# A change to a kernel

A Trainium2 kernel in raw Bass. Each change is traced through the code before it is run; then its result is given, and at the end why.

## The inputs

From the reference program:

~~~python
kernel_name = 'mk_conv_preact_d2_conv_nchw128_1a9ae1'
~~~

The reference program's inputs, by name, type and shape:

~~~text
x: float32 [16, 128, 64, 64]
L0_conv_g_pos: float32 [3, 128, 128, 3, 3]
L0_conv_g_neg: float32 [3, 128, 128, 3, 3]
L0_conv_bias: float32 [128]
L0_conv_input_factor: float32 []
L0_conv_output_factor: float32 []
L1_conv_Wq: float32 [64, 128]
L1_conv_Wk: float32 [64, 128]
L1_conv_Wv: float32 [64, 128]
L1_conv_B: float32 [64, 64]
L1_conv_Wm: float32 [128, 64]
~~~

## The kernel

This version passes the check below. Parts that the changes do not touch are left out, as marked.

~~~python
from contextlib import ExitStack
import concourse.bass as bass
from concourse import mybir
ALU = mybir.AluOpType
ACT = mybir.ActivationFunctionType
F32 = mybir.dt.float32
F16 = mybir.dt.float16
I16 = mybir.dt.int16
P = 128
B, H, W = 16, 64, 64
NP = 3
IC = 64
GROUP = 4
EPS = 1e-5
ROWS = 16
NG = H // ROWS
PX = ROWS * W
HALF = PX // 2
TILES = ROWS // 4
HPX = 2 * PX
HALVES = 2
STEPS = HALVES * NP
SLOTS = 6 * STEPS
FIRST = 22
CYCLE = 9
RING = 4
# ... lines 27 to 55 left out
WSCALE = 64.0
STEP = 2.0 ** -8
CSCALE = 4.0
PRODUCTS = 6
KAPPA = C * 0.01 / STEP / CSCALE
CLIP = 16.0 / STEP
ROOT = (KAPPA * ALPHA) ** 0.5
def conv_layers_kernel(nc, x, g_pos, g_neg, bias, in_factor, out_factor, Wq, Wk, Wv, Bm, Wm, out):
    x_v = x.rearrange("b c h w -> c b (h w)")
    out_v = out.rearrange("b c h w -> c b (h w)")
    gp_v = g_pos.rearrange("i o c y x -> o i (c y x)")
    gn_v = g_neg.rearrange("i o c y x -> o i (c y x)")
    ctx = ExitStack()
    with ctx:
        def sb(name, shape, dt=F32):
            return ctx.enter_context(nc.sbuf_tensor(name, shape, dt))
        def sem(name):
            return ctx.enter_context(nc.semaphore(name))
        xr = [sb(f"xr{i}", [P, H * W]) for i in range(RING)]
        f = sb("f", [P, H + 2, W])
        T = sb("T", [P, 2, 3, H // 4, 2, W], F16)
        shared = sb("shared", [P, NP * 4 * 3 * P + 4 * 3 * P])
        y2 = [shared[:, k * PX:(k + 1) * PX] for k in range(2)]
        second = [shared[:, 4 * PX + k * HALF:4 * PX + (k + 1) * HALF] for k in range(4)]
        t32 = sb("t32", [P, 3, TILES, 2, W])
        WH = sb("WH", [P, NP, 3, PRODUCTS, P], F16)
        WL = sb("WL", [P, NP, 3, PRODUCTS, P], F16)
        q16 = [sb(f"q16{i}", [P, PX], I16) for i in range(2)]
        m2 = sb("m2", [P, 2, HALF])
        duo = sb("duo", [P, 3, HALF])
        duo_flat = duo[:, :, :].rearrange("p a n -> p (a n)")
        delta = duo_flat[:, 0:PX].rearrange("p (t k c) -> p t k c", k=4, c=W)
        ab = duo_flat[:, PX:PX + HALF].rearrange("p (t e c) -> p t e c", e=2, c=W)
        uall = sb("uall", [P, NP, HPX], I16)
        u = [uall[:, i, :] for i in range(NP)]
        junk = sb("junk", [P, PX], F16)
        zf = second[3]
        z32 = sb("z32", [P, PX])
        last_t = T[:, :, :, :, :, :].rearrange("p a b c d e -> p (a b c d e)")
        last_f = f[:, :, :].rearrange("p r w -> p (r w)").bitcast(F16)
        def work(name, dt, size):
            first = sb(name, [P, size], dt) if dt == F16 else second[("ek", "ekv", "rec").index(name)]
            half_words = size * (2 if dt == F32 else 1)
            out = [first[:, :] if dt == F16 else first]
            src, at = (last_f, free_f) if name == "rec" else (last_t, free_t)
            for k in range(1, NG):
                piece = src[:, at[0]:at[0] + half_words]
                out.append(piece.bitcast(F32) if dt == F32 else piece)
                at[0] += half_words
            return out
        free_t, free_f = [0], [0]
        zh = work("zh", F16, PX)
        zl = work("zl", F16, PX)
        ek = work("ek", F32, HALF)
        ekv = work("ekv", F32, HALF)
        rec = work("rec", F32, HALF)
        def two(name, shape):
            return [sb(f"{name}{i}", shape) for i in range(2)]
        shift = two("shift", [P, 1])
        moments = [sb(f"moments{i}", [P, 2, NG]) for i in range(2)]
# ... lines 116 to 121 stand in the diff
        gv = two("gv", [P, 1])
        rs = two("rs", [P, 1])
        sc1 = sb("sc1", [P, 1])
        bi1 = sb("bi1", [P, 1])
        bi2 = sb("bi2", [P, 1])
        wqkv = [sb(f"wqkv{i}", [P, 3 * IC], F16) for i in range(2)]
        eb2 = sb("eb2", [P, P])
        wmf = sb("wmf", [P, P])
        ident = sb("ident", [P, P])
        gsum = sb("gsum", [P, P])
        mask = sb("mask", [P, GROUP])
        mask_made = sem("mask_made")
        mhalf = sb("mhalf", [P, 1])
        bcol = sb("bcol", [P, 1])
        inf = sb("inf", [P, 1])
        outf = sb("outf", [P, 1])
        fin = sb("fin", [P, 1])
        CK = P * 9
        gp = xr[2][:, 0:NP * CK]
        gn = xr[3][:, 0:NP * CK]
        U = shared[:, 0:NP * 4 * 3 * P].rearrange("p (i j y c) -> p i j y c", i=NP, j=4, y=3)
        parts = shared[:, NP * 4 * 3 * P:(NP + 1) * 4 * 3 * P].rearrange("p (j y c) -> p j y c", j=4, y=3)
        eye4 = sb("eye4", [P, P])
        wqk_in, wv_in, bm_in, wm_in = (xr[3][:, NP * CK + n * P:NP * CK + (n + 1) * P] for n in range(4))
        A = [ctx.enter_context(nc.psum_tensor(f"A{i}", [P, 2, HALF], F32)) for i in range(2)]
        low_pair = ctx.enter_context(nc.psum_tensor("B", [P, 2, HALF], F32))
        last_pair = ctx.enter_context(nc.psum_tensor("L", [P, 2, HALF], F32))
        L = [last_pair[:, i, :] for i in range(2)]
        banks = [[t[:, 0, :], t[:, 1, :]] for t in (last_pair, A[0], A[1], low_pair)]
        QUART = HALF // 2
        sums = [[t[:, :, at:at + QUART] for at in (0, QUART)] for t in (last_pair, A[0], A[1], low_pair)]
        def by_half(t):
            return t.rearrange("p (r n) -> p r n", n=QUART)
        loaded = [sem(f"loaded{g}") for g in range(NG)]
        stored = [sem(f"stored{g}") for g in range(NG)]
        g_loaded = [sem(f"g_loaded{i}") for i in range(NP)]
        small_loaded = sem("small_loaded")
        factors_loaded = sem("factors_loaded")
        pads_zero = sem("pads_zero")
# ... lines 161 to 172 stand in the diff
        small_turned = sem("small_turned")
        small_high = sem("small_high")
        small_done = sem("small_done")
        low_ready = sem("low_ready")
        mid_ready = sem("mid_ready")
        plus_made = sem("plus_made")
        minus_made = sem("minus_made")
        inner_made = sem("inner_made")
        m2_copied = sem("m2_copied")
        mid_mixed = sem("mid_mixed")
        conv_ready = sem("conv_ready")
        rounded = sem("rounded")
        doubled = sem("doubled")
        clipped = sem("clipped")
        clipped_last = sem("clipped_last")
        summed = sem("summed")
        combined = sem("combined")
# ... lines 190 to 200 left out
        stats_in = [sem("stats_in0"), sem("stats_in1")]
        shifted = [sem("shifted0"), sem("shifted1")]
        passed = [sem("passed0"), sem("passed1")]
# ... lines 204 to 235 left out
        def waits_apart(eng, *waits):
            values = [v if isinstance(v, int) else eng.to_reg(v) for _, v in waits]
            eng.wait_ge(consts_made, 1)
# ... lines 239 to 244 left out
        def tap_weights(i):
            return gp[:, i * CK:(i + 1) * CK].rearrange("p (c y x) -> p x y c", y=3, x=3)
# ... lines 247 to 274 left out
                for k in range(RING):
                    phase(p + k, (2 + k) % RING, (True, True, True, True))
            phase(B - 2, (B - 2) % RING, (True, True, True, True))
            phase(B - 1, (B - 1) % RING, (True, True, True, False))
            phase(B, B % RING, (True, True, False, False))
        @block.sync
        def _(sp):
            def load(image, m, g):
                cols = slice(g * PX, (g + 1) * PX)
                sp.dma_start(xr[m][:, cols].rearrange("p (a n) -> p a n", a=1),
                             x_v[:, bass.ds(image, 1), cols]).then_inc(loaded[g], 16)
            def store(image, m, k):
                if isinstance(image, int) and image == B - 1:
                    sp.wait_ge(second_done, k + 1)
                else:
                    sp.wait_ge(y_added[k % 2], nth(image, 32, 16 * (k // 2) + 15))
                cols = slice(k * PX, (k + 1) * PX)
# ... lines 292 to 304 stand in the diff
            sp.dma_start(wqk_in[IC:P, :], Wk).then_inc(small_loaded, 16)
            sp.dma_start(wv_in[0:IC, :], Wv).then_inc(small_loaded, 16)
            sp.wait_ge(zeroed, 1)
            sp.dma_start(bm_in[0:IC, 0:IC], Bm).then_inc(small_loaded, 16)
            sp.dma_start(bm_in[IC:P, IC:P], Bm).then_inc(small_loaded, 16)
            sp.dma_start(wm_in[:, 0:IC], Wm).then_inc(small_loaded, 16)
            sp.dma_start(wm_in[:, IC:P], Wm).then_inc(small_loaded, 16)
            for g in range(NG):
                sp.wait_ge(stats_in[0], g + 1)
                load(1, 1, g)
            def phase(p, m, images):
                prev2, prev, cur, nxt = images
                if prev2:
                    for k in range(1, NG):
                        store(p - 2, (m + 2) % RING, k)
                if isinstance(p, int) and p == 0:
# ... lines 321 to 328 stand in the diff
                        sp.wait_ge(stats_in[0], nth(p + 1, NG, g))
                        if prev2:
                            sp.wait_ge(stored[g], nth(p, 16, 15, 2))
                        load(p + 2, (m + 2) % RING, g)
                if prev and cur:
                    store(p - 1, (m + 3) % RING, 0)
                if not cur:
                    for k in range(NG):
                        store(p - 1, (m + 3) % RING, k)
            phases(sp, phase)
            for k in range(NG):
                sp.wait_ge(stored[k], 16 * B)
        @block.tensor
        def _(pe):
            def turn_weights(i, y):
                if y == 0:
                    pe.wait_ge(sums_made, i + 1)
                d = tap_weights(i)
# ... lines 347 to 350 left out
                for j in range(PRODUCTS):
                    src = d[:, 0 if j == 0 else 2, y, :] if j in (0, 5) else U[:, i, j - 1, y, :]
                    last = nc.tensor.matmul(bank[:, j * P:(j + 1) * P], src,
# ... lines 354 to 374 left out
            def middle(p, parity, n, j, images):
                prev2, prev, cur, nxt = images
                h, i = divmod(n, NP)
                if j == 2:
                    if i == 0:
                        pe.wait_ge(th_ready, nth(p, NP * NG, NP * (2 * h + 2) - 1))
# ... lines 381 to 397 left out
            def outer(p, parity, n, j):
                h, i = divmod(n, NP)
# ... lines 400 to 408 left out
            def project(bank, cols, w, parts=range(3), crossed=False):
                high, low = (t[:, cols * IC:(cols + 1) * IC] for t in wqkv)
                for m in parts:
                    lhsT, rhs = ((high, zh[w]), (low, zh[w]), (high, zl[w]))[m]
                    for h in range(2):
                        src = rhs[:, h * HALF:(h + 1) * HALF]
                        out = bank[h * IC:(h + 1) * IC, :]
                        if crossed:
                            src = rhs.rearrange("p (r c n) -> p c r n", r=2, n=QUART)[:, h]
                            out = by_half(out)
                        last = nc.tensor.matmul(out, lhsT, src, start=m == 0, stop=m == 2, skip_group_check=True)
# ... lines 420 to 438 left out
            def numerator_denominator(image, k, w):
                waits_apart(pe, (ekv_ready, nth(image, NG, k)))
                for out, src in zip(sums[w], (ek[w], ekv[w])):
                    for c in range(2):
                        for r in range(2):
                            rows = slice(r * IC, (r + 1) * IC)
                            last = nc.tensor.matmul(out[c * IC:(c + 1) * IC, r, :], eb2[rows, rows],
                                                    src[rows, c * QUART:(c + 1) * QUART], start=True, stop=True)
# ... lines 447 to 450 left out
            def mix(image, k, w):
                pe.wait_ge(o_ready, nth(image, NG, k))
                for h in range(2):
                    half = slice(h * IC, (h + 1) * IC)
                    last = nc.tensor.matmul(banks[w][h], wmf[half, :], rec[w][half, :], start=True, stop=True)
                last.then_inc(mix_ready, 1)
            def second_layer(image, c):
                k, at = divmod(c, CYCLE)
                if at == L2_PE[0]:
                    keys_values(image, k, 0)
                if at == L2_PE[1]:
                    numerator_denominator(image, k, 0)
                if at == L2_PE[2]:
                    queries(image, k, 0)
                if at == L2_PE[3]:
# ... lines 466 to 504 left out
            pe.wait_ge(consts_made, 1)
# ... lines 506 to 510 left out
        def _(act):
            def high_weights(i):
                for y in range(3):
                    n = 3 * i + y
                    act.wait_ge(w_turned, n + 1)
                    nc.scalar.copy(WH[:, i, y, :, :].rearrange("p j o -> p (j o)"), turned(n)).then_inc(w_high, 1)
            def small_weights():
                act.wait_ge(small_turned, 1)
                nc.scalar.activation(wqkv[0][:, :], L[0][:, 0:3 * IC], ACT.Identity, scale=WSCALE)
                nc.scalar.activation(wmf[:, :], L[1][:, P:2 * P], ACT.Identity, scale=WSCALE).then_inc(small_high, 1)
# ... lines 521 to 524 left out
            def level(image, m, q):
                if q == 0:
                    act.wait_ge(scale_ready, nth(image, 1, 0))
                b = q % 2
                if not (isinstance(image, int) and image == 0 and q < 2):
                    act.wait_ge(f_ready, nth(image, NG, q - 2))
                nc.scalar.activation(q16[b][:, :], xr[m][:, q * PX:(q + 1) * PX], ACT.Identity,
                                     bias=bi1[:, :], scale=sc1[:, :]).then_inc(leveled, 1)
            def cubic(image, q):
                b = q % 2
                act.wait_ge(quantised, nth(image, NG, q))
                if not (isinstance(image, int) and image == 0):
                    act.wait_ge(t_ready, nth(image, NG, min(q + 1, NG - 1), 1))
                nc.scalar.activation(f_rows(q), integers(q), ACT.Square, scale=ROOT
                                     ).then_inc(squared, 1)
            def rows_high(image, parity, g):
                act.wait_ge(t_ready, nth(image, NG, g))
                if not (isinstance(image, int) and image == 0):
                    act.wait_ge(conv_ready, nth(image, STEPS, NP * (g // 2 + 1) - 1, 1))
# ... lines 544 to 549 stand in the diff
                        act.wait_ge(spread[which], nth(image, 1, 0, 1))
                    nc.scalar.activation(shift[which][:, :], src[:, 0:1], ACT.Identity, scale=-1.0
                                         ).then_inc(shifted[which], 1)
                    act.wait_ge(shifted[which], nth(image, 1, 0))
                if before:
                    act.wait_ge(stats_in[before[0]], nth(before[1], NG, before[2]))
                for k, func in enumerate((ACT.Identity, ACT.Square)):
                    if k:
                        act.wait_ge(passed[which], nth(image, NG, q))
                    nc.scalar.activation(junk[:, :], src[:, q * PX:(q + 1) * PX], func, bias=shift[which][:, :],
                                         accum_out=moments[which][:, k, q:q + 1]
                                         ).then_inc(stats_in[which] if k else passed[which], 1)
            def stats_x(image, m, q, before):
                act.wait_ge(loaded[q], nth(image, 16, 15))
                channel_stats(0, xr[m], image, q, before)
            def stats_x1(image, m, q, before):
                act.wait_ge(first_done, nth(image, HALVES, q // 2))
                channel_stats(1, xr[m], image, q, before)
# ... lines 568 to 572 left out
            def adc_round(p, n, first):
                h, i = divmod(n, NP)
# ... lines 575 to 579 left out
            def double(p, h):
                act.wait_ge(rounded, nth(p, STEPS, NP * h))
                act.wait_ge(inner_made, nth(p, STEPS, NP * h))
                nc.scalar.activation(u[0], u[0], ACT.Identity, scale=2.0).then_inc(doubled, 1)
            def add_bias(p, m, h):
                xh = xr[m][:, h * HPX:(h + 1) * HPX]
                nc.scalar.activation(xh, xh, ACT.Identity, bias=bcol[:, :]).then_inc(biased, 1)
            def z_high(image, m, k, w):
                if k == 0:
                    act.wait_ge(z_scale, nth(image, 1, 0))
                nc.scalar.activation(zh[w], xr[m][:, k * PX:(k + 1) * PX], ACT.Identity,
                                     bias=bi2[:, :], scale=rs[1][:, :]).then_inc(zh_ready, 1)
            def z_split(image, m, k):
# ... lines 593 to 596 left out
                nc.scalar.activation(z32[:, :], xr[m][:, k * PX:(k + 1) * PX], ACT.Identity,
                                     bias=bi2[:, :], scale=rs[1][:, :]).then_inc(z_made, 1)
# ... lines 599 to 602 left out
            def exponent(image, k, w):
                act.wait_ge(kv_ready, nth(image, NG, k))
                nc.scalar.activation(ek[w], banks[w][0], ACT.Exp, scale=1.0 / WSCALE).then_inc(exp_ready, 1)
            def guess(image, k, w):
# ... lines 607 to 609 left out
                nc.scalar.activation(rec[w], ek[w], ACT.Exp, scale=-1.0).then_inc(guess_ready, 1)
            def evict(image, k):
# ... lines 612 to 614 left out
                nc.scalar.activation(y2[k % 2].rearrange("p (r c n) -> p c r n", r=2, n=QUART),
                                     last_pair[:, :, :].rearrange("p c (r n) -> p c r n", r=2), ACT.Identity,
                                     scale=1.0 / WSCALE).then_inc(evicted, 1)
            def second_layer(image, m, c):
                k, at = divmod(c, CYCLE)
                if at == L2_ACT[3]:
                    evict(image, k)
                if at == L2_ACT[0]:
                    exponent(image, k, 0)
                if at == L2_ACT[1]:
                    guess(image, k, 0)
                if at == L2_ACT[2] and k < NG - 1:
                    z_split(image, m, k + 1)
            def phase(p, m, images):
# ... lines 629 to 631 left out
                for slot in range(SLOTS):
# ... lines 633 to 652 left out
                    if first and slot in (3, 9):
                        high_weights(1 + slot // 9)
                    if first and slot == 14:
                        small_weights()
                    if nxt and slot in X_STATS:
                        q = X_STATS.index(slot)
                        stats_x(p + 1, after, q, (0, p + 1, q - 1) if q else (1, p - 1, 1) if prev else (0, p, 3))
# ... lines 660 to 667 left out
                        double(p, DOUBLE.index(slot))
                    if cur and slot in BIAS:
                        add_bias(p, m, BIAS.index(slot))
                    if cur and slot in HIGH[2:]:
                        rows_high(p, m % 2, HIGH.index(slot))
                    if nxt and slot in LEVEL:
                        level(p + 1, after, LEVEL.index(slot))
                    if nxt and slot in SQUARE:
                        cubic(p + 1, SQUARE.index(slot))
                    if nxt and slot in HIGH[:2]:
                        rows_high(p + 1, 1 - m % 2, HIGH.index(slot))
                if not cur and prev:
                    for k in range(NG):
                        z_high(p - 1, before, k, k)
                    for k in range(NG):
                        exponent(p - 1, k, k)
                        if k:
# ... lines 685 to 702 stand in the diff
        @block.vector
        def _(dve):
# ... lines 705 to 720 stand in the diff
                    ).then_inc(parts_made, 1)
                dve.wait_ge(parts_made, made + 3)
# ... lines 723 to 728 stand in the diff
            def low_weights(i, y):
                n = 3 * i + y
                dve.wait_ge(w_high, n + 1)
                nc.vector.scalar_tensor_tensor(out=WL[:, i, y, :, :].rearrange("p j o -> p (j o)"),
                                               in0=turned(n), scalar=1.0,
                                               in1=WH[:, i, y, :, :].rearrange("p j o -> p (j o)"),
                                               op0=ALU.mult, op1=ALU.subtract).then_inc(w_done, 1)
            def small_low():
                dve.wait_ge(b_exp, 2)
                dve.wait_ge(small_high, 1)
                nc.vector.tensor_scalar(fin[:, :], outf[:, :], 2.0 * STEP, None, ALU.mult)
# ... lines 740 to 745 stand in the diff
                dve.wait_ge(passed[which], nth(image, NG, NG - 1))
                nc.vector.tensor_reduce(total[which][:, :], moments[which][:, :, :], mybir.AxisListType.X, ALU.add
                                        ).then_inc(totalled[which], 1)
                dve.wait_ge(totalled[which], nth(image, 1, 0))
                nc.vector.tensor_scalar(mean[which][:, :], total[which][:, 0:1], 1.0 / N, None, ALU.mult
                                        ).then_inc(averaged[which], 1)
                dve.wait_ge(averaged[which], nth(image, 2, 0))
                nc.vector.scalar_tensor_tensor(out=gin[which][:, GROUP:GROUP + 1], in0=total[which][:, 0:1],
                                               scalar=mean[which][:, :], in1=total[which][:, 1:2],
                                               op0=ALU.mult, op1=ALU.subtract)
                nc.vector.tensor_scalar(chan[which][:, :], mean[which][:, :], shift[which][:, :], None, ALU.subtract
                                        ).then_inc(averaged[which], 1)
                dve.wait_ge(averaged[which], nth(image, 2, 1))
                nc.vector.tensor_scalar(gin[which][:, 0:GROUP], mask[:, :], chan[which][:, :], None, ALU.mult
                                        ).then_inc(spread[which], 1)
            def group_moments(which, image):
                sums = low_pair[:, which, :]
                dve.wait_ge(grouped[which], nth(image, 1, 0))
                nc.vector.bn_stats(gst[which][:, :], sums[:, 0:GROUP]).then_inc(gstats[which], 1)
                waits_apart(dve, (gstats[which], nth(image, 1, 0)))
                nc.vector.bn_aggr(gmv[which][:, :], gst[which][:, :]).then_inc(gmean[which], 1)
                dve.wait_ge(gmean[which], nth(image, 1, 0))
                nc.vector.tensor_scalar(gv[which][:, :], sums[:, GROUP:GROUP + 1], -1.0 / (GROUP * H * W),
                                        gmv[which][:, 1:2], ALU.mult, ALU.add).then_inc(gvar[which], 1)
            def quantise(image, q):
                dve.wait_ge(leveled, nth(image, NG, q))
                nc.vector.tensor_scalar(integers(q), q16[q % 2][:, :], LEVELS, -LEVELS, ALU.min, ALU.max
                                        ).then_inc(quantised, 1)
            def cubic_f(image, q):
                dve.wait_ge(squared, nth(image, NG, q))
                nc.vector.scalar_tensor_tensor(out=f_rows(q), in0=f_rows(q), scalar=KAPPA, in1=integers(q),
                                               op0=ALU.add, op1=ALU.mult).then_inc(f_ready, 1)
# ... lines 778 to 782 left out
            def transform(image, g, mixed):
                dve.wait_ge(f_ready, nth(image, NG, min(g + 1, NG - 1)))
                if not (isinstance(image, int) and image == 0 and g == 0):
                    dve.wait_ge(th_ready, nth(image, NP * NG, NP * g - 1))
# ... lines 787 to 789 left out
                at = g * ROWS
                flat = duo_flat[:, 0:PX].rearrange("p (k w) -> p k w", w=W)
                nc.vector.tensor_tensor(flat, f[:, at + 2:at + 2 + ROWS, :], f[:, at:at + ROWS, :], ALU.subtract
                                        ).then_inc(delta_made, 1)
                mid = f[:, at + 1:at + 1 + ROWS, :].rearrange("p (t r) w -> p t (r w)", r=4)
                nc.vector.scalar_tensor_tensor(out=ab.rearrange("p t e w -> p t (e w)"),
                                               in0=mid[:, :, 0:2 * W], scalar=-4.0, in1=mid[:, :, 2 * W:4 * W],
                                               op0=ALU.mult, op1=ALU.add).then_inc(ab_made, 1)
                dve.wait_ge(delta_made, nth(image, NG, g))
                nc.vector.scalar_tensor_tensor(out=t32[:, 0].rearrange("p t e w -> p t (e w)"),
                                               in0=delta[:, :, 0:2].rearrange("p t e w -> p t (e w)"), scalar=-4.0,
                                               in1=delta[:, :, 2:4].rearrange("p t e w -> p t (e w)"),
                                               op0=ALU.mult, op1=ALU.add)
                for e, c in ((0, 2.0), (1, -2.0)):
                    nc.vector.scalar_tensor_tensor(out=t32[:, 1, :, e, :], in0=delta[:, :, 1], scalar=c,
                                                   in1=delta[:, :, 2], op0=ALU.mult, op1=ALU.add)
                dve.wait_ge(ab_made, nth(image, NG, g))
                nc.vector.tensor_tensor(t32[:, 2, :, 0, :], ab[:, :, 1, :], ab[:, :, 0, :], ALU.add)
                nc.vector.tensor_tensor(t32[:, 2, :, 1, :], ab[:, :, 1, :], ab[:, :, 0, :], ALU.subtract
                                        ).then_inc(t_ready, 1)
            def mix_middle(p, n, images):
                prev2, prev, cur, nxt = images
                h, i = divmod(n, NP)
# ... lines 813 to 823 left out
                for g, slot in enumerate(TRANSFORM):
# ... lines 825 to 833 left out
                nc.vector.tensor_tensor(minus, near, m2[:, 0, :], ALU.subtract)
                nc.vector.tensor_tensor(plus, far, m2[:, 1, :], ALU.add).then_inc(plus_made, 1)
                dve.wait_ge(plus_made, nth(p, STEPS, n))
                nc.vector.tensor_tensor(near, near, m2[:, 0, :], ALU.add)
                nc.vector.tensor_tensor(far, far, m2[:, 1, :], ALU.subtract).then_inc(minus_made, 1)
                dve.wait_ge(minus_made, nth(p, STEPS, n))
                nc.vector.scalar_tensor_tensor(out=rows[:, :, 2], in0=tiles(plus), scalar=4.0, in1=tiles(near),
                                               op0=ALU.mult, op1=ALU.add)
                nc.vector.scalar_tensor_tensor(out=rows[:, :, 1], in0=tiles(far), scalar=2.0, in1=tiles(minus),
                                               op0=ALU.mult, op1=ALU.add).then_inc(inner_made, 1)
                dve.wait_ge(inner_made, nth(p, STEPS, n))
                nc.vector.tensor_tensor(near, near, plus, ALU.add)
                nc.vector.scalar_tensor_tensor(out=far, in0=far, scalar=8.0, in1=minus, op0=ALU.mult, op1=ALU.add
                                               ).then_inc(mid_mixed, 1)
            def combine_planes(p, h):
                dve.wait_ge(doubled, nth(p, HALVES, h))
                nc.vector.tensor_scalar(u[0], u[0], 2.0 * CLIP, -2.0 * CLIP, ALU.min, ALU.max).then_inc(clipped, 1)
                dve.wait_ge(rounded, nth(p, STEPS, NP * h + 1))
                dve.wait_ge(inner_made, nth(p, STEPS, NP * h + 1))
                nc.vector.tensor_scalar(u[1], u[1], CLIP, -CLIP, ALU.min, ALU.max).then_inc(clipped, 1)
                dve.wait_ge(clipped, nth(p, 2 * HALVES, 2 * h + 1))
                nc.vector.tensor_tensor(u[1], u[0], u[1], ALU.add).then_inc(summed, 1)
            def first_residual(p, m, h):
                xh = xr[m][:, h * HPX:(h + 1) * HPX]
                dve.wait_ge(rounded, nth(p, STEPS, NP * h + 2))
                dve.wait_ge(inner_made, nth(p, STEPS, NP * h + 2))
# ... lines 860 to 862 left out
                nc.vector.tensor_tensor(u[1], u[1], u[2], ALU.add).then_inc(combined, 1)
                dve.wait_ge(combined, nth(p, HALVES, h))
                dve.wait_ge(biased, nth(p, HALVES, h))
                nc.vector.scalar_tensor_tensor(out=xh, in0=u[1], scalar=fin[:, :], in1=xh, op0=ALU.mult, op1=ALU.add
                                               ).then_inc(first_done, 1)
            def weighted_values(image, k, w):
                dve.wait_ge(exp_ready, nth(image, NG, k))
                nc.vector.scalar_tensor_tensor(out=ekv[w], in0=banks[w][1], scalar=1.0 / WSCALE, in1=ek[w],
                                               op0=ALU.mult, op1=ALU.mult).then_inc(ekv_ready, 1)
            def ratio(image, k, w):
                dve.wait_ge(guess_ready, nth(image, NG, k))
                nc.vector.tensor_tensor(sums[w][0], sums[w][0], by_half(rec[w]), ALU.mult).then_inc(rec_ready, 1)
                dve.wait_ge(rec_ready, nth(image, NG, k))
                nc.vector.scalar_tensor_tensor(out=by_half(rec[w]), in0=sums[w][0], scalar=2.0, in1=by_half(rec[w]),
                                               op0=ALU.subtract, op1=ALU.mult).then_inc(refined, 1)
                dve.wait_ge(refined, nth(image, NG, k))
                nc.vector.tensor_tensor(by_half(rec[w]), sums[w][1], by_half(rec[w]), ALU.mult).then_inc(ratio_ready, 1)
            def gate(image, k, w):
                dve.wait_ge(q_ready, nth(image, NG, k))
                dve.wait_ge(ratio_ready, nth(image, NG, k))
                nc.vector.scalar_tensor_tensor(out=rec[w], in0=banks[w][0], scalar=-1.0 / WSCALE, in1=rec[w],
                                               op0=ALU.mult, op1=ALU.mult).then_inc(o_ready, 1)
            def second_residual(image, m, k, w):
                dve.wait_ge(mix_ready, nth(image, NG, k))
                for h in range(2):
                    xh = xr[m][:, k * PX:(k + 1) * PX].rearrange("p (r c n) -> p c r n", r=2, n=QUART)[:, h]
                    last = nc.vector.scalar_tensor_tensor(out=xh, in0=by_half(banks[w][h]), scalar=1.0 / WSCALE,
                                                          in1=xh, op0=ALU.mult, op1=ALU.add)
                last.then_inc(second_done, 1)
            def last_z_low(image, m, k):
                z32 = (t32[:, :, :, :, :].rearrange("p j t e w -> p (j t e w)")[:, 0:PX],
                       duo_flat[:, 0:PX])[k // 2]
                dve.wait_ge(z_scale, nth(image, 1, 0))
                nc.vector.tensor_scalar(z32, xr[m][:, k * PX:(k + 1) * PX], rs[1][:, :], bi2[:, :],
                                        ALU.mult, ALU.add).then_inc(last_zf, 1)
                dve.wait_ge(last_zf, k // 2 + 1)
                dve.wait_ge(zh_ready, nth(image, NG, k))
                nc.vector.tensor_tensor(zl[k], z32, zh[k], ALU.subtract).then_inc(last_zl, 1)
            def second_layer(image, m, c):
                k, at = divmod(c, CYCLE)
                if at == L2_DVE[0]:
                    weighted_values(image, k, 0)
                if at == L2_DVE[1]:
                    ratio(image, k, 0)
                if at == L2_DVE[2]:
                    gate(image, k, 0)
            def phase(p, m, images):
# ... lines 910 to 912 left out
                for slot in range(SLOTS):
                    n, place = divmod(slot, 6)
                    if first and slot == 0:
                        quantise(0, 3)
                    if first and slot == 1:
                        cubic_f(0, 3)
# ... lines 919 to 952 left out
                    if nxt and slot in QUANTISE:
                        quantise(p + 1, QUANTISE.index(slot))
                    if nxt and slot in CUBIC:
                        cubic_f(p + 1, CUBIC.index(slot))
# ... lines 957 to 959 left out
                    for k in (0, 2):
                        last_z_low(p - 1, before, k)
                    weighted_values(p - 1, 0, 0)
                    weighted_values(p - 1, 1, 1)
                    for k in range(NG):
                        ratio(p - 1, k, k)
                        if k < NG - 2:
                            weighted_values(p - 1, k + 2, k + 2)
                        if k:
                            gate(p - 1, k - 1, k - 1)
                    gate(p - 1, NG - 1, NG - 1)
                    for k in range(NG):
                        second_residual(p - 1, before, k, k)
            nc.vector.memset(bm_in, 0.0).then_inc(zeroed, 1)
            nc.vector.memset(eb2[:, :], 0.0).then_inc(zeroed, 1)
            for r in (0, H + 1):
                nc.vector.memset(f[:, r, :], 0.0).then_inc(pads_zero, 1)
# ... lines 977 to 997 stand in the diff
        @block.gpsimd
        def _(pool):
            c = const_step
            nc.gpsimd.memset(ident[:, :], 0.0).then_inc(c, 1)
            pool.wait_ge(c, 1)
            nc.gpsimd.affine_select(out=ident[:, :], in_=ident[:, :], compare_op=ALU.not_equal, fill=1.0,
                                    base=0, pattern=[[-1, P]], channel_multiplier=1).then_inc(c, 1)
            nc.gpsimd.memset(gsum[:, :], 1.0).then_inc(c, 1)
            pool.wait_ge(c, 2)
            nc.gpsimd.tensor_scalar(eye4[:, :], ident[:, :], CSCALE, None, ALU.mult).then_inc(c, 1)
            gs = gsum[:, :].rearrange("p (b j) -> p b j", j=GROUP)
            pool.wait_ge(c, 4)
            nc.gpsimd.affine_select(out=gs, in_=gs, compare_op=ALU.is_ge, fill=0.0, base=0,
                                    pattern=[[-GROUP, P // GROUP], [0, GROUP]], channel_multiplier=1).then_inc(c, 1)
            pool.wait_ge(c, 5)
            nc.gpsimd.affine_select(out=gs, in_=gs, compare_op=ALU.is_ge, fill=0.0, base=GROUP - 1,
                                    pattern=[[GROUP, P // GROUP], [0, GROUP]], channel_multiplier=-1).then_inc(c, 1)
            pool.wait_ge(c, 6)
            nc.gpsimd.memset(mhalf[:, :], -0.5).then_inc(consts_made, 1)
            pool.wait_ge(consts_made, 1)
            pool.wait_ge(mask_made, 1)
            def weight_difference(i):
                pool.wait_ge(g_loaded[i], 32)
                gi = gp[:, i * CK:(i + 1) * CK]
                nc.gpsimd.tensor_tensor(gi, gi, gn[:, i * CK:(i + 1) * CK], ALU.subtract).then_inc(w_diff, 1)
            def inverse_std(which, image):
                s = pool_step[which]
                waits_apart(pool, (gvar[which], nth(image, 1, 0)))
                nc.gpsimd.tensor_scalar(rs[which][:, :], gv[which][:, :], EPS, None, ALU.add).then_inc(s, 1)
                pool.wait_ge(s, nth(image, 2, 0))
                nc.gpsimd.tensor_tensor(rs[which][:, :], rs[which][:, :], mhalf[:, :], ALU.pow).then_inc(s, 1)
            def scale_x(image):
# ... lines 1030 to 1035 left out
                nc.gpsimd.tensor_tensor(sc1[:, :], rs[0][:, :], inf[:, :], ALU.mult).then_inc(scale_made, 1)
                waits_apart(pool, (scale_made, nth(image, 1, 0)))
                nc.gpsimd.tensor_scalar(bi1[:, :], gmv[0][:, 0:1], sc1[:, :], -1.0, ALU.mult, ALU.mult
                                        ).then_inc(scale_ready, 1)
            def scale_z(image):
                inverse_std(1, image)
                waits_apart(pool, (pool_step[1], nth(image, 2, 1)))
                nc.gpsimd.tensor_scalar(bi2[:, :], gmv[1][:, 0:1], rs[1][:, :], -1.0, ALU.mult, ALU.mult
                                        ).then_inc(z_scale, 1)
            def z_rest(image, k):
                for h in range(2):
                    cols = slice(h * HALF, (h + 1) * HALF)
                    waits_apart(pool, (zh_ready, nth(image, NG, k)))
                    nc.gpsimd.tensor_tensor(zl[0][:, cols], z32[:, cols], zh[0][:, cols], ALU.subtract
                                            ).then_inc(zl_ready, 1)
            def z_low(image, m, k, w):
                for h in range(2):
# ... lines 1053 to 1058 left out
                    nc.gpsimd.tensor_scalar(zf, xr[m][:, c * HALF:(c + 1) * HALF], rs[1][:, :],
                                            bi2[:, :], ALU.mult, ALU.add).then_inc(zf_ready, 1)
                    pool.wait_ge(zf_ready, done + 1)
                    pool.wait_ge(zh_ready, nth(image, NG, k))
                    cols = slice(h * HALF, (h + 1) * HALF)
                    nc.gpsimd.tensor_tensor(zl[w][:, cols], zf, zh[w][:, cols], ALU.subtract
                                            ).then_inc(zl_ready, 1)
            def rows_low(image, parity, g):
                for pair in range(3):
                    waits_apart(pool, (th_ready, nth(image, NP * NG, NP * g + pair)))
                    high, low = (T[:, part, pair, g * TILES:(g + 1) * TILES, :, :]
                                 .rearrange("p t e w -> p (t e w)") for part in range(2))
                    last = nc.gpsimd.tensor_tensor(low, t32[:, pair, :, :, :].rearrange("p t e w -> p (t e w)"),
                                                   high, ALU.subtract)
                last.then_inc(tl_ready, 1)
            def add_mix(image, m, k):
                waits_apart(pool, (evicted, nth(image, NG, k)))
                nc.gpsimd.dma_start(xr[m][:, k * PX:(k + 1) * PX], y2[k % 2], accum_op=ALU.add
                                    ).then_inc(y_added[k % 2], 16)
            def second_layer(image, m, c):
                k, at = divmod(c, CYCLE)
                if at == L2_POOL[0] and k < NG - 1:
                    z_rest(image, k + 1)
                if at == L2_POOL[1]:
                    add_mix(image, m, k)
            def phase(p, m, images):
# ... lines 1085 to 1087 left out
                    late, soon = second_places(p, slot)
                    if prev2:
                        for c in late:
                            second_layer(p - 2, two_before, c)
                    if prev and cur and slot == FIRST - 1:
                        z_rest(p - 1, 0)
                    if prev and cur:
                        for c in soon:
                            second_layer(p - 1, before, c)
                    if cur and slot in LOW[2:]:
                        rows_low(p, m % 2, LOW.index(slot))
                    if nxt and slot in LOW[:2]:
                        rows_low(p + 1, 1 - m % 2, LOW.index(slot))
                    if nxt and slot == X_MOMENTS:
                        scale_x(p + 1)
                    if prev and slot == X1_MOMENTS:
                        scale_z(p - 1)
# ... lines 1105 to 1114 stand in the diff
        "L1_conv_Wq", "L1_conv_Wk", "L1_conv_Wv", "L1_conv_B", "L1_conv_Wm"]
_OUT = ((B, P, H, W), "float32")
def kernel(**inputs):
    import numpy as _np
    import concourse.bacc as _bacc
    from concourse import mybir as _mybir
    from concourse.bass_utils import run_bass_kernel_spmd as _run
    nc = _bacc.Bacc("TRN2", target_bir_lowering=False, num_devices=1)
    arrays, args = {}, []
    for name in _INS:
        a = _np.atleast_1d(_np.ascontiguousarray(inputs[name]))
        arrays[f"in_{name}_dram"] = a
        args.append(nc.dram_tensor(f"in_{name}_dram", a.shape, _mybir.dt.from_np(a.dtype), kind="ExternalInput").ap())
    shape, dtype = _OUT
    args.append(nc.dram_tensor("out_0_dram", shape, _mybir.dt.from_np(_np.dtype(dtype)), kind="ExternalOutput").ap())
    conv_layers_kernel(nc, *args)
    r = _run(nc, [arrays], core_ids=[0])
    return r.results[0]["out_0_dram"]
~~~

## The check

Each version is built for the chip and then run in the instruction-level simulator with its race detector on. The run must end, and the outputs must be finite and agree with the reference within bounds. A version can fail by a data race, a semaphore race, a deadlock, NaN or inf, wrong values, a read of memory that it has not written, or a refusal by the build. The simulator fills memory that was never written with NaN and refuses most reads of bytes that still belong to an earlier tile.

## Change 1, to the kernel above

~~~diff
--- before.py
+++ after.py
@@ -116,6 +116,9 @@
         total = two("total", [P, 2])
         mean = two("mean", [P, 1])
         chan = two("chan", [P, 1])
+        hst = sb("hst", [P, NG, 6])
+        hmv = sb("hmv", [P, 2])
+        hch = sb("hch", [P, 1])
         gin = two("gin", [P, GROUP + 1])
         gst = two("gst", [P, 6])
         gmv = two("gmv", [P, 2])
@@ -161,12 +164,14 @@
         consts_made = sem("consts_made")
         factor_scaled = sem("factor_scaled")
         const_step = sem("const_step")
-        w_diff0 = sem("w_diff0")
         w_diff = sem("w_diff")
         w_turned = sem("w_turned")
         w_high = sem("w_high")
         w_done = sem("w_done")
         parts_made = sem("parts_made")
+        first_parts = sem("first_parts")
+        head_stats = sem("head_stats")
+        head_moments = sem("head_moments")
         sums_made = sem("sums_made")
         zeroed = sem("zeroed")
         b_exp = sem("b_exp")
@@ -292,13 +297,14 @@
                 sp.dma_start(out_v[:, bass.ds(image, 1), cols],
                              xr[m][:, cols].rearrange("p (a n) -> p a n", a=1)
                              ).then_inc(stored[k], 16)
-            load(0, 0, 0)
+            for g in range(NG):
+                load(0, 0, g)
+            for t, src in ((gp, gp_v), (gn, gn_v)):
+                sp.dma_start(t[:, 0:CK], src[:, 0, :]).then_inc(g_loaded[0], 16)
             sp.dma_start(inf[:, :], in_factor.partition_broadcast(P)).then_inc(factors_loaded, 16)
             sp.dma_start(bcol[:, :], bias.rearrange("(c a) -> c a", a=1)).then_inc(factors_loaded, 16)
             sp.dma_start(outf[:, :], out_factor.partition_broadcast(P)).then_inc(factors_loaded, 16)
-            for g in range(1, NG):
-                load(0, 0, g)
-            for i in range(NP):
+            for i in range(1, NP):
                 sp.dma_start(gp[:, i * CK:(i + 1) * CK], gp_v[:, i, :]).then_inc(g_loaded[i], 16)
                 sp.dma_start(gn[:, i * CK:(i + 1) * CK], gn_v[:, i, :]).then_inc(g_loaded[i], 16)
             sp.dma_start(wqk_in[0:IC, :], Wq).then_inc(small_loaded, 16)
@@ -321,8 +327,7 @@
                     sp.wait_ge(w_turned, 9)
                     sp.wait_ge(sums_made, NP)
                 if isinstance(p, int) and p == 1:
-                    sp.wait_ge(w_diff0, 1)
-                    sp.wait_ge(w_diff, NP - 1)
+                    sp.wait_ge(w_diff, NP)
                     sp.wait_ge(small_turned, 1)
                 if nxt and not (isinstance(p, int) and p + 2 >= B):
                     for g in range(NG):
@@ -544,6 +549,25 @@
                 for pair in range(3):
                     nc.scalar.copy(T[:, 0, pair, g * TILES:(g + 1) * TILES, :, :], t32[:, pair]
                                    ).then_inc(th_ready, 1)
+            def head_stats_x(q):
+                act.wait_ge(loaded[q], 16)
+                if q == 0:
+                    nc.scalar.activation(shift[0][:, :], xr[0][:, 0:1], ACT.Identity, scale=-1.0).then_inc(shifted[0], 1)
+                    act.wait_ge(shifted[0], 1)
+                else:
+                    act.wait_ge(stats_in[0], q)
+                for k, func in enumerate((ACT.Identity, ACT.Square)):
+                    if k:
+                        act.wait_ge(passed[0], q + 2)
+                    nc.scalar.activation(junk[:, :], xr[0][:, q * PX:(q + 1) * PX], func, bias=shift[0][:, :],
+                                         accum_out=moments[0][:, k, q:q + 1]
+                                         ).then_inc(stats_in[0] if k else passed[0], 2)
+            def first_scaled():
+                d = tap_weights(0)
+                act.wait_ge(w_diff, 1)
+                for k in range(2):
+                    nc.scalar.activation(parts[:, k], d[:, 1 + k], ACT.Identity, scale=-CSCALE / 6
+                                         ).then_inc(first_parts, 1)
             def channel_stats(which, src, image, q, before):
                 if q == 0:
                     if not (isinstance(image, int) and image == 0):
@@ -685,18 +709,19 @@
                             guess(p - 1, k - 1, k - 1)
                     guess(p - 1, NG - 1, NG - 1)
             nc.scalar.preload_act_table_set("natural_log_exp_and_others")
+            act.wait_ge(consts_made, 1)
+            head_stats_x(0)
+            head_stats_x(2)
             act.wait_ge(factors_loaded, 16 * 3)
             nc.scalar.activation(inf[:, :], inf[:, :], ACT.Identity, scale=LEVELS).then_inc(factor_scaled, 1)
-            act.wait_ge(consts_made, 1)
-            for q in range(NG):
-                stats_x(0, 0, q, (0, 0, q - 1) if q else ())
+            first_scaled()
             level(0, 0, 0)
             level(0, 0, 1)
             cubic(0, 0)
             cubic(0, 1)
-            high_weights(0)
             level(0, 0, 2)
             cubic(0, 2)
+            high_weights(0)
             rows_high(0, 0, 0)
             rows_high(0, 0, 1)
             phases(act, phase)
@@ -705,16 +730,16 @@
             def weight_sums(i):
                 d = tap_weights(i)
                 half, right, left, far = (parts[:, k] for k in range(4))
+                dve.wait_ge(w_diff, i + 1)
+                made = 4 * i - 2
+                stt = nc.vector.scalar_tensor_tensor
                 if i:
-                    dve.wait_ge(w_diff, i)
                     dve.wait_ge(sums_made, i)
+                    nc.vector.tensor_scalar(half, d[:, 1], -CSCALE / 6, None, ALU.mult).then_inc(parts_made, 1)
+                    nc.vector.tensor_scalar(right, d[:, 2], -CSCALE / 6, None, ALU.mult).then_inc(parts_made, 1)
+                    dve.wait_ge(parts_made, made + 2)
                 else:
-                    dve.wait_ge(w_diff0, 1)
-                made = 4 * i
-                stt = nc.vector.scalar_tensor_tensor
-                nc.vector.tensor_scalar(half, d[:, 1], -CSCALE / 6, None, ALU.mult).then_inc(parts_made, 1)
-                nc.vector.tensor_scalar(right, d[:, 2], -CSCALE / 6, None, ALU.mult).then_inc(parts_made, 1)
-                dve.wait_ge(parts_made, made + 2)
+                    dve.wait_ge(first_parts, 2)
                 stt(out=left, in0=d[:, 0], scalar=-CSCALE / 6, in1=right, op0=ALU.mult, op1=ALU.add
                     ).then_inc(parts_made, 1)
                 stt(out=far, in0=d[:, 0], scalar=CSCALE / 24, in1=right, op0=ALU.mult, op1=ALU.subtract
@@ -723,6 +748,8 @@
                 nc.vector.tensor_tensor(U[:, i, 0], left, half, ALU.add)
                 nc.vector.tensor_tensor(U[:, i, 1], left, half, ALU.subtract)
                 dve.wait_ge(parts_made, made + 4)
+                if not i:
+                    quantise(0, 0)
                 stt(out=U[:, i, 2], in0=half, scalar=-0.5, in1=far, op0=ALU.mult, op1=ALU.add)
                 stt(out=U[:, i, 3], in0=half, scalar=0.5, in1=far, op0=ALU.mult, op1=ALU.add
                     ).then_inc(sums_made, 1)
@@ -740,6 +767,26 @@
                 nc.vector.scalar_tensor_tensor(out=wqkv[1][:, :], in0=L[0][:, 0:3 * IC], scalar=WSCALE,
                                                in1=wqkv[0][:, :], op0=ALU.mult, op1=ALU.subtract
                                                ).then_inc(small_done, 1)
+            def head_sums():
+                count = 2.0 * PX
+                nc.vector.memset(moments[0][:, :, 3], 0.0).then_inc(head_moments, 1)
+                for i, q in enumerate((1, 3)):
+                    dve.wait_ge(loaded[q], 16)
+                    for h in range(2):
+                        at = q * PX + h * HALF
+                        nc.vector.bn_stats(hst[:, 2 * i + h, :], xr[0][:, at:at + HALF]).then_inc(head_stats, 1)
+                dve.wait_ge(head_stats, NG)
+                nc.vector.bn_aggr(hmv[:, :], hst[:, :, :].rearrange("p a b -> p (a b)")).then_inc(head_stats, 1)
+                dve.wait_ge(head_stats, NG + 1)
+                dve.wait_ge(shifted[0], 1)
+                nc.vector.tensor_scalar(hch[:, :], hmv[:, 0:1], shift[0][:, :], None, ALU.add).then_inc(head_stats, 1)
+                dve.wait_ge(head_stats, NG + 2)
+                nc.vector.tensor_scalar(moments[0][:, 0, 1:2], hch[:, :], count, None, ALU.mult).then_inc(head_moments, 1)
+                nc.vector.scalar_tensor_tensor(out=hmv[:, 0:1], in0=hch[:, :], scalar=hch[:, :], in1=hmv[:, 1:2],
+                                               op0=ALU.mult, op1=ALU.add).then_inc(head_stats, 1)
+                dve.wait_ge(head_stats, NG + 3)
+                nc.vector.tensor_scalar(moments[0][:, 1, 1:2], hmv[:, 0:1], count, None, ALU.mult).then_inc(head_moments, 1)
+                dve.wait_ge(head_moments, 3)
             def spread_stats(which, image):
                 N = float(H * W)
                 dve.wait_ge(stats_in[which], nth(image, NG, NG - 1))
@@ -977,21 +1024,19 @@
             dve.wait_ge(const_step, 2)
             nc.vector.tensor_reduce(mask[:, :], ident[:, :].rearrange("p (b j) -> p j b", j=GROUP),
                                     mybir.AxisListType.X, ALU.add).then_inc(mask_made, 1)
+            head_sums()
             spread_stats(0, 0)
             group_moments(0, 0)
-            dve.wait_ge(g_loaded[0], 32)
-            nc.vector.tensor_tensor(gp[:, 0:CK], gp[:, 0:CK], gn[:, 0:CK], ALU.subtract).then_inc(w_diff0, 1)
             weight_sums(0)
-            quantise(0, 0)
             quantise(0, 1)
             cubic_f(0, 0)
             cubic_f(0, 1)
             dve.wait_ge(pads_zero, 2)
             quantise(0, 2)
             transform(0, 0, ())
+            cubic_f(0, 2)
             for y in range(3):
                 low_weights(0, y)
-            cubic_f(0, 2)
             transform(0, 1, ())
             weight_sums(1)
             phases(dve, phase)
@@ -1105,10 +1150,11 @@
                 if not cur:
                     for k in (1, 3):
                         z_low(p - 1, before, k, k)
+            weight_difference(0)
             weight_difference(1)
-            weight_difference(2)
             scale_x(0)
             rows_low(0, 0, 0)
+            weight_difference(2)
             rows_low(0, 0, 1)
             phases(pool, phase)
 _INS = ["x", "L0_conv_g_pos", "L0_conv_g_neg", "L0_conv_bias", "L0_conv_input_factor", "L0_conv_output_factor",
~~~

### Trace

1. Hunks in order.
- New SBUF tiles `hst`, `hmv`, `hch`, a few hundred bytes at most.
- `w_diff0` is removed; `first_parts`, `head_stats` and `head_moments` are added.
- SP now issues all four `load(0, 0, g)` first, then the `g_loaded[0]` pair, then the factors, then pairs 1 and 2.
- The SP wait at `p == 1` becomes `w_diff >= NP`.
- ACT gets `head_stats_x` (increments of 2 on `passed[0]` and `stats_in[0]`) and `first_scaled` (writes `parts` 0 and 1).
- The ACT prologue takes chunks 0 and 2 only, and `high_weights(0)` moves after `cubic(0, 2)`.
- DVE `weight_sums` is rebased to `made = 4 * i - 2`, with `quantise(0, 0)` placed inside it.
- DVE gets `head_sums` for chunks 1 and 3, writing `moments[0]` columns 1 and 3.
- The DVE prologue is reordered, and Pool takes over `weight_difference(0)`.

2. Statistics arithmetic. ACT gives the sum of (x - x0) and of its square for chunks 0 and 2, in columns 0 and 2. DVE runs `bn_stats` on four pieces of HALF = 512, and `bn_aggr` flattens 4 x 6 = 24 values. `hch` = mean + shift = mean - x0. Column 1 gets 2048*hch and 2048*(hch^2 + var), the same quantities over 2 x 1024 values. Column 3 is zeroed. The total over `moments[0]` is therefore that of the old scheme.

3. Ordering inside `head_sums`. `head_stats` reaches 4 after the pieces, 5 after the aggregate, 6 after `hch` and 7 after the overwrite of `hmv[:, 0:1]`. Each consumer waits 4, 5, 6 or 7. The overwrite follows the wait for 6, so the read of old `hmv[:, 0:1]` is finished. `head_moments` reaches 3 (memset, column 1 of each row) and is waited at 3. `shift[0]` is guarded by `shifted[0] >= 1`. These are SBUF operands with matching [P,1] shapes, and DVE's columns are disjoint from ACT's.

4. ACT counts. q = 0: `passed` becomes 2, the Square waits `q + 2` = 2, `stats_in` becomes 2. q = 2: it waits `stats_in >= 2`, `passed` becomes 4, the Square waits 4, `stats_in` becomes 4. `spread_stats` waits 4 on both. Image 1 continues from 4, as `nth` expects. The reuse of `junk` is covered.

5. Weight path. For i = 0, `first_parts` is waited at 2; left and far bring `parts_made` to 1 and 2, and the waits are -2+3 = 1 and -2+4 = 2. For i = 1, made = 2: half and right reach 4, waited at 4; left and far reach 5 and 6. For i = 2, made = 6: waits 8, 9, 10. The overwrite of half at i = 1 follows `sums_made >= 1`. ACT's `parts[:, k]` and `d[:, 1 + k]` are both [P, 3, 128]. Pool adds one `w_diff` per plane in order 0, 1, 2, which suits `i + 1` and the SP wait for 3.

6. Is there a circular wait? DVE passes `group_moments`, then needs `w_diff` 1 (Pool, from DMA, its own constants and `mask_made`, which DVE raises before `head_sums`) and `first_parts` (ACT, which needs only `w_diff`, factors and its own statistics). `quantise(0, 0)` needs `leveled` 1, which needs `scale_ready`; Pool makes that after `weight_difference(1)` and `gvar`, both free of `weight_sums`. ACT `cubic(0, 2)` needs `quantised` 3, which DVE issues before `low_weights`. DVE `cubic_f(0, 2)` precedes its wait on `w_high`, matching ACT's `high_weights(0)` after `cubic(0, 2)`. `transform(0, 1)` needs `th_ready` 3 from `rows_high(0, 0, 0)`, reachable after the low weights drain. The turn's bank waits and the place behind `integers` are left out. No printed cycle exists.

7. The SP loop that was not edited: `for g in range(NG): sp.wait_ge(stats_in[0], g + 1)` then `load(1, 1, g)`. Its destination `xr[1]` has no earlier user in the printed prologue (weights sit in `xr[2]` and `xr[3]`), so what does the wait protect? It protects `loaded[g]`, which both `load(0, 0, g)` and `load(1, 1, g)` raise by 16. Before the change, `stats_in[0] >= g + 1` meant ACT had passed `loaded[g] >= 16`.

8. By hand with the new increments:
- g = 0 waits 1; value 2 comes after chunk 0, so `loaded[0]` is consumed.
- g = 1 waits 2; value 2 also comes after chunk 0 alone. Neither engine need have waited on `loaded[1]`.
- g = 2 waits 3, met at 4, after ACT's wait on `loaded[2]`.
- g = 3 waits 4, after chunk 2; `loaded[3]` is awaited by DVE only.
SP can thus issue `load(1, 1, 1)` and `load(1, 1, 3)` while DVE is still at `dve.wait_ge(loaded[q], 16)`.

9. Does another line order this? SP's only printed earlier wait is `zeroed >= 1`, from DVE's opening memset of `bm_in`, issued before `head_sums`. No SP wait names `head_stats`. Could queue order save it? The Trainium skill's DMA page says completion is not FIFO per issuing engine, and that two DMAs in flight sharing a semaphore can fill each other's count before the first has fully landed. So `loaded[1] >= 16` can be met by a mixture of increments from images 0 and 1, and `bn_stats` could then read unlanded parts of `xr[0]`. The same holds for `loaded[3]`.

10. Later loads: `load(2, 2, g)` waits `stats_in[0]` for image 1, where ACT again waits on every chunk with increments of one. The flaw is confined to the head.

11. Weighing. Arithmetic, counters and engine order hold. The unedited gate on `stats_in[0]` no longer implies consumption of `loaded[1]` and `loaded[3]`. The first fault expected is a semaphore race on `loaded[1]`, with a possible data race on `xr[0]` as its consequence. A pass would require the detector to treat same-queue completions as ordered.

Verdict before the run: it fails with a semaphore race (chance of passing: 14 in 100).

### Result

The version failed with a semaphore race.

~~~text
SemaphoreRace: SP (I-76) increments semaphore 102:loaded1 from 16 to 32 and is not ordered after DVE (I-9242)'s wait for it >= 16, which can be met by SP (I-53) (incremented it to 16) and also by this update: on hardware the wait may pass after either.
~~~

## Trying a fix

Step 8 found this: I-76 is `load(1, 1, 1)` raising `loaded1` from 16 to 32, I-53 is `load(0, 0, 1)`, and I-9242 is the chunk 1 wait in `head_sums`. SP needs order after DVE's waits; `loaded[3]` has the same gap, and `head_stats` supplies both.

~~~diff
--- before.py
+++ after.py
@@ -318,4 +318,6 @@
             for g in range(NG):
                 sp.wait_ge(stats_in[0], g + 1)
+                if g % 2:
+                    sp.wait_ge(head_stats, g)
                 load(1, 1, g)
             def phase(p, m, images):
~~~

`head_stats` reaches 1 only after DVE's wait on `loaded[1]`, and 3 only after its wait on `loaded[3]`, so the odd loads follow both. All increments of `head_stats` come from DVE, and `head_sums` needs only loads that SP issued earlier, so no circular wait appears. The remaining risk is a fault in the reordered prologue that the first race hid, such as one resting on the left-out place of `integers`. Chance of passing: 80 in 100.

The patched version passed the check.

The pass confirms, for the simulator only, that the extra waits order both odd loads and that no hidden fault remained. The patch cures the fault: each wait asks for the first `bn_stats` after DVE's matching load wait. The even loads get no new wait of their own, though `load(1, 1, 2)` stands behind the wait for `head_stats` of 1 in SP's queue. "SP needs order after DVE's waits" is also too strict: order after all the increments that DVE's wait counted, as from an SP wait for `loaded[g]` of 16, would also serve. "`head_sums` needs only loads that SP issued earlier" is too narrow: it also waits on `shifted[0]`, which ACT raises after its waits on `consts_made`, from Pool's opening constants, and on `loaded[0]`. Neither needs a later SP instruction, so there is still no cycle.

## Why change 1 failed

Before the change, ACT's `stats_x` waited on every `loaded[q]` before adding 1 to `stats_in[0]`; that protected the reuse of each load semaphore. After the change, the increment by `load(1, 1, 1)` is ordered neither after DVE's wait nor after the increments of `load(0, 0, 1)` that the wait counts. The message says that the wait may pass after either update, and the Trainium skill's DMA page says that two DMAs in flight on one semaphore can fill each other's count before the first has landed. A chip could therefore let `bn_stats` read stale parts of `xr[0]`. Such harm depends on timing; not run on a chip.

The trace in hindsight. The forecast before the first run was right. Steps 7 to 9 decided it. Step 6 is inexact where it says that ACT "needs only `w_diff`, factors and its own statistics": ACT's prologue first waits on `consts_made`, which Pool raises before `weight_difference(0)`, so this adds no cycle. The message confirms the semaphore, the values 16 and 32, and the waiting engine. The same gap on `loaded[3]` is not named by the message; it follows from the code, and the patched version closes it with the wait for `head_stats` of 3. The pass of the patched version also settles, for the simulator, the open doubts of step 6 about left-out bank waits and `integers`, the statistics arithmetic of step 2, and the orders and counts of steps 3 to 5. The possible data race on `xr[0]` was not reported.

To carry over. When part of a consumer's work moves to another engine and the remaining increments grow to keep the total, check each unedited intermediate wait on that semaphore for what it still proves, above all where it gates a second DMA on a shared load semaphore.
